# A change to a kernel

A Trainium2 kernel in raw Bass for eight cores. Each change is traced through the code before it is run; then its result is given, and at the end why.

## The inputs

From the reference program:

~~~python
kernel_name = 'mk_seq_postln_d1_jaxref_1024_14341f'
def setup_inputs(seed: int = 0):
    np.random.seed(seed)
    _w = jnp.asarray
    def _L0_attn_setup():
        import jax, jax.numpy as jnp
        import numpy as np
        B, S, H = (2, 8192, 1024)
        NUM_HEADS = 16
        HEAD_DIM = H // NUM_HEADS
        KERNEL = 7
        DILATION = 1
        SCALE = 1.0 / np.sqrt(HEAD_DIM)
        key = jax.random.key(seed)
        ks = jax.random.split(key, 9)
        init = 0.02
        return {'hidden_states': jax.random.normal(ks[0], (B, S, H), dtype=jnp.float32), 'w_q': jax.random.normal(ks[1], (H, H), dtype=jnp.float32) * init, 'b_q': jnp.zeros((H,), dtype=jnp.float32), 'w_k': jax.random.normal(ks[2], (H, H), dtype=jnp.float32) * init, 'b_k': jnp.zeros((H,), dtype=jnp.float32), 'w_v': jax.random.normal(ks[3], (H, H), dtype=jnp.float32) * init, 'b_v': jnp.zeros((H,), dtype=jnp.float32), 'w_o': jax.random.normal(ks[4], (H, H), dtype=jnp.float32) * init, 'b_o': jnp.zeros((H,), dtype=jnp.float32)}
    _L0_attn_in = _L0_attn_setup()
    def _L0_ffn_setup():
        import jax, jax.numpy as jnp
        import numpy as np
        B, T, C, E, K = (4, 4096, 1024, 8, 2)
        H = 4 * C
        key = jax.random.key(seed)
        ks = jax.random.split(key, 7)
        s = 0.02
        return {'x': jax.random.normal(ks[0], (B, T, C), jnp.float32), 'gate_w': jax.random.normal(ks[1], (C, E), jnp.float32) * s, 'gate_b': jnp.zeros((E,), jnp.float32), 'w1': jax.random.normal(ks[2], (E, C, H), jnp.float32) * s, 'b1': jnp.zeros((E, H), jnp.float32), 'w2': jax.random.normal(ks[3], (E, H, C), jnp.float32) * s, 'b2': jnp.zeros((E, C), jnp.float32)}
    _L0_ffn_in = _L0_ffn_setup()
    _d = {
        "L0_attn_hidden_states": _L0_attn_in["hidden_states"],
        "L0_attn_w_q": _L0_attn_in["w_q"],
        "L0_attn_b_q": _L0_attn_in["b_q"],
        "L0_attn_w_k": _L0_attn_in["w_k"],
        "L0_attn_b_k": _L0_attn_in["b_k"],
        "L0_attn_w_v": _L0_attn_in["w_v"],
        "L0_attn_b_v": _L0_attn_in["b_v"],
        "L0_attn_w_o": _L0_attn_in["w_o"],
        "L0_attn_b_o": _L0_attn_in["b_o"],
        "L0_ffn_gate_w": _L0_ffn_in["gate_w"],
        "L0_ffn_gate_b": _L0_ffn_in["gate_b"],
        "L0_ffn_w1": _L0_ffn_in["w1"],
        "L0_ffn_b1": _L0_ffn_in["b1"],
        "L0_ffn_w2": _L0_ffn_in["w2"],
        "L0_ffn_b2": _L0_ffn_in["b2"],
    }
    _x0 = _d["L0_attn_hidden_states"]
    _d["L0_attn_hidden_states"] = jax.random.normal(jax.random.fold_in(jax.random.key(seed), 1), (2, 8192, 1024), dtype=_x0.dtype)
    del _x0
    return _d
~~~

## The kernel

This version passes the check below. Parts that the changes do not touch are left out, as marked.

~~~python
import numpy as np
from contextlib import ExitStack
import concourse.bass as bass
import concourse.mybir as mybir
from concourse.bass_utils import run_bass_kernel_spmd
from concourse.alu_op_type import AluOpType
F32 = mybir.dt.float32
BF16 = mybir.dt.bfloat16
I32 = mybir.dt.int32
AF = mybir.ActivationFunctionType
AX = mybir.AxisListType
SEQ = 8192
D = 1024
CORE_T = 2048
NE = 8
HF = 4096
NG = 4
GCOLS = 1024
NEG = -1.0e30
BQ = 58
NBLK = 36
NSTEP = NBLK // 2
CHUNKS = ((0, 8), (8, 16), (16, 24), (24, 32), (32, 36))
WC = 470
OTR = 512
ENGS = ("pe", "act", "dve", "pool", "sp")
_DEC = {"pe": "tensor", "act": "scalar", "dve": "vector", "pool": "gpsimd", "sp": "sync"}
CAP = 576
ROWS = 2048
XROWS = NE * ROWS
XW = D + 16
ZW = 780
DMA_SEMS = ("sSET", "sSETp", "sXB0", "sXB1", "sXB2", "sXB3", "sWQA", "sWQB", "sWKA", "sWKB",
            "sWV", "sWO", "sXR0", "sXR1", "sXR2", "sXR3", "sZ",
            "sX1S0", "sX1S1", "sX1S2", "sX1S3", "sSC0", "sSC1", "sSC2", "sSC3", "sSC4", "sSC5", "sSC6", "sSC7",
            "sW1_0", "sW1_1", "sW1_2", "sW1_3", "sW2_0", "sW2_1", "sW2_2", "sW2_3",
            "sXG", "sB2", "sYS0", "sYS1", "sYS2", "sYS3", "sYS4", "sG0", "sG1", "sG2", "sG3", "sG4",
            "sRC", "sXL0", "sXL1", "sGA0", "sGA1", "sGB0", "sGB1",
            "sO0", "sO1")
class Prog:
    def __init__(self, nc, stack):
        self.nc = nc
        names = list(DMA_SEMS) + ["sPE", "sACT", "sDVE", "sPL"]
        self.h = {n: stack.enter_context(nc.semaphore(n)) for n in names}
        self.v = {n: 0 for n in names}
        self.q = {e: [] for e in ENGS}
        self.waited = {e: {n: 0 for n in names} for e in ENGS}
        self.floor = {n: 0 for n in names}
    def op(self, eng, fn, waits=(), inc=None, k=1):
        ev = None
        if inc is not None:
            self.v[inc] += k
            ev = (inc, self.v[inc])
        ws = tuple(w for w in waits if w is not None)
        self.q[eng].append((fn, ws, inc, k))
        return ev
    def last(self):
        return [(n, self.v[n]) for n in ("sPE", "sACT", "sDVE", "sPL")]
    def run(self):
        q = self.q
        self.q = {e: [] for e in ENGS}
        nc = self.nc
        for eng, engobj in (("pe", nc.tensor), ("act", nc.scalar), ("dve", nc.vector), ("pool", nc.gpsimd),
                            ("sp", nc.sync)):
            self.emit(eng, engobj, q[eng])
    def barrier(self):
        self.nc.all_engine_barrier()
        for n in self.v:
            if n not in DMA_SEMS:
                self.floor[n] = self.v[n]
    def emit(self, eng, engobj, ops):
        for fn, waits, incname, k in ops:
            for (sn, val) in waits:
                if val <= self.floor[sn]:
                    continue
                if self.waited[eng][sn] >= val:
                    continue
                engobj.wait_ge(self.h[sn], val)
                self.waited[eng][sn] = val
            inst = fn(engobj)
            if incname is not None:
                inst.then_inc(self.h[incname], k)
    def flush(self, name):
        q = self.q
        self.q = {e: [] for e in ENGS}
        with self.nc.Block(name) as blk:
            for eng in ENGS:
                ops = q[eng]
                if not ops:
                    continue
                def body(engobj, ops=ops, eng=eng):
                    self.emit(eng, engobj, ops)
                getattr(blk, _DEC[eng])(body)
        for n in self.v:
            if n not in DMA_SEMS:
                self.floor[n] = self.v[n]
def emit_experts(nc, p, S2, v, w1_ev):
    w1_d, w2_d, b2_d, xg_d, out_d = v["w1_d"], v["w2_d"], v["b2_d"], v["xg_d"], v["out_d"]
    id_bf, b1pc, eps = v["id_bf"], v["b1pc"], v["eps"]
    HC = CAP // 2
    sb2 = lambda n, s, d: S2.enter_context(nc.sbuf_tensor("m_" + n, s, d))
    ps2 = lambda n, s, d: S2.enter_context(nc.psum_tensor("m_" + n, s, d))
    TT = CAP // 128
    REM = CAP - TT * 128
    w1b = v["wA"]
    w2b = [sb2("w2b%d" % i, [128, 8 * D], BF16) for i in range(NG)]
    hT = sb2("hT", [128, 32 * CAP], BF16)
    xgs = sb2("xgs", [128, TT * D + 512], BF16)
    xgT = sb2("xgT", [128, 8 * CAP], BF16)
    zb = [sb2("z%d" % i, [128, D if i < TT else 512], F32) for i in range(TT + 1)]
    b2f = sb2("b2f", [128, D], F32)
    rec = sb2("rec", [128, (TT + 1) * 8], F32)
    dec = [sb2("dec%d" % i, [128, (TT + 1) * 3], F32) for i in range(2)]
    rix = [sb2("rix%d" % i, [128, TT + 1], I32) for i in range(2)]
    dtm = sb2("dtm", [128, (TT + 1) * 4], F32)
    fst = sb2("fst", [128, (TT + 1) * 20], F32)
    pH = [ps2("pH%d" % i, [128, 1024], F32) for i in range(2)]
    pY = [ps2("pY%d" % i, [128, 1024], F32) for i in range(2)]
    done = v["done"]
    def col(e_i, i, t, r0=0, r1=128):
        return dec[e_i % 2][r0:r1, i * (TT + 1) + t: i * (TT + 1) + t + 1]
    w2_ev, h_ev, relu_ev, y_ev, xg_ev, xt_ev, b2_ev, tr_ev, rec_ev, dec_ev = ({} for _ in range(10))
    g_ev, mix_ev, z_ev, ms_ev, ap_ev, st_ev = ({} for _ in range(6))
    limits = {}
    def limit(e, n):
        if n not in limits:
            limits[n] = e.to_reg(n)
        return limits[n]
    def load_w1(e_i, g):
        w1_ev[(e_i, g)] = p.op(
            "pool",
            lambda e: e.dma_start(
                w1b[g][:].rearrange("p (c n) -> p c n", c=8),
                w1_d.ap()[e_i, :, g * GCOLS:(g + 1) * GCOLS].rearrange("(c p) n -> p c n", p=128)),
            waits=[h_ev.get((e_i - 1, g * 8 + 7))] + ([xg_ev[0]] if e_i == 0 else []), inc="sW1_%d" % g, k=16)
    def load_w2(e_i, g):
        w2_ev[(e_i, g)] = p.op(
            "pool",
            lambda e: e.dma_start(
                w2b[g][:].rearrange("p (c n) -> p c n", c=8),
                w2_d.ap()[e_i, g * GCOLS:(g + 1) * GCOLS, :].rearrange("(c p) n -> p c n", p=128)),
            waits=[y_ev.get((e_i - 1, TT, g))] + (done if e_i == 0 else []), inc="sW2_%d" % g, k=16)
    def load_xg(e_i):
        p.op("sp",
             lambda e: e.dma_start(
                 xgs[:, 0:TT * D].bitcast(I32).rearrange("p (t n) -> p t n", t=TT),
                 xg_d.ap()[e_i * ROWS: e_i * ROWS + TT * 128, 0:D // 2].rearrange("(t p) n -> p t n", p=128)),
             waits=[tr_ev.get((e_i - 1, TT))] + (done if e_i == 0 else []), inc="sXG", k=16)
        for h in range(2):
            xg_ev[e_i] = p.op(
                "sp",
                lambda e, h=h: e.dma_start(
                    xgs[h * 64: h * 64 + REM, TT * D: TT * D + 512].bitcast(I32),
                    xg_d.ap()[e_i * ROWS + TT * 128: e_i * ROWS + CAP, h * 256: h * 256 + 256]),
                waits=(), inc="sXG", k=16)
    def load_rec(e_i):
        rb = rec[:].bitcast(I32)
        p.op("sp",
             lambda e: e.dma_start(
                 rb[:, 0:TT * 8].rearrange("p (t n) -> p t n", t=TT),
                 xg_d.ap()[e_i * ROWS: e_i * ROWS + TT * 128, D // 2:XW // 2].rearrange("(t p) n -> p t n", p=128)),
             waits=[dec_ev.get(e_i - 1)] + (done if e_i == 0 else []), inc="sRC", k=16)
        for h in range(2):
            rec_ev[e_i] = p.op(
                "sp",
                lambda e, h=h: e.dma_start(
                    rb[h * 64: h * 64 + REM, TT * 8: TT * 8 + 8],
                    xg_d.ap()[e_i * ROWS + TT * 128: e_i * ROWS + CAP, D // 2:XW // 2]),
                waits=(), inc="sRC", k=16)
    def decode(e_i):
# ... lines 171 to 174 left out
        ix = rix[e_i % 2]
        dv = lambda fn, waits: p.op("dve", fn, waits=waits, inc="sDVE")
        old = [ap_ev.get((e_i - 2, TT)), st_ev.get((e_i - 2, TT))] + (done if e_i == 0 else [])
        em = dv(lambda e: e.tensor_single_scalar(m, code, float(NE - e_i), AluOpType.is_equal),
# ... lines 179 to 190 left out
    def load_b2(e_i):
        b2_ev[e_i] = p.op("sp", lambda e: e.dma_start(b2f[:], b2_d.ap()[e_i:e_i + 1, :].to_broadcast([128, D])),
                          waits=[mix_ev.get((e_i - 1, i)) for i in (TT, TT - 1)] + (done if e_i == 0 else []), inc="sB2", k=16)
    def index(e_i, t):
        ix = rix[e_i % 2][:, t: t + 1]
        if t < TT:
            return out_d.ap(), ix, CORE_T - 1
        return out_d.ap().rearrange("r (h n) -> (r h) n", h=2), ix, 2 * CORE_T - 1
    def fetch(e_i, t):
        src, ix, top = index(e_i, t)
        g_ev[(e_i, t)] = p.op(
            "pool", lambda e: e.indirect_dma_start(
                zb[t][:], None, src, bass.IndirectOffsetOnAxis(ix, 0), bounds_check=limit(e, top), oob_is_err=False),
            waits=[dec_ev[e_i], zero_ev] + [st_ev.get((e_i - 1, i)) for i in range(TT + 1)], inc="sG%d" % t, k=16)
    def store(e_i, t):
        dst, ix, top = index(e_i, t)
        st_ev[(e_i, t)] = p.op(
            "pool", lambda e: e.indirect_dma_start(
                dst, bass.IndirectOffsetOnAxis(ix, 0), zb[t][:], None, bounds_check=limit(e, top), oob_is_err=False),
            waits=[ap_ev[(e_i, t)]], inc="sYS%d" % t, k=16)
    def mix(e_i, t):
        z = zb[t]
        parts = [(0, 128, 0, D)] if t < TT else [(h * 64, h * 64 + 64, h * 512, h * 512 + 512) for h in range(2)]
        for r0, r1, c0, c1 in parts:
            w = col(e_i, 0, t, r0, r1)
            mix_ev[(e_i, t)] = p.op(
                "dve", lambda e, w=w, r0=r0, r1=r1, c0=c0, c1=c1: e.scalar_tensor_tensor(
                    z[r0:r1, 0:c1 - c0], b2f[r0:r1, c0:c1], w, z[r0:r1, 0:c1 - c0], AluOpType.mult, AluOpType.add),
                waits=[g_ev[(e_i, t)], b2_ev[e_i]], inc="sDVE")
    def add_y(e_i, t):
        z, pb, n = zb[t], pY[t % 2], D if t < TT else 512
        c = lambda i, k=1, r0=0, r1=128: fst[r0:r1, t * 20 + i: t * 20 + i + k]
        w, s = col(e_i, 0, t), col(e_i, 1, t)
        dv = lambda fn, waits: p.op("dve", fn, waits=waits, inc="sDVE")
        a = z_ev[(e_i, t)] = dv(lambda e: e.scalar_tensor_tensor(z[:], pb[:, 0:n], w, z[:], AluOpType.mult, AluOpType.add),
                                [y_ev[(e_i, t, NG - 1)], mix_ev[(e_i, t)]])
        for q in range(n // 512):
            b = dv(lambda e, q=q: e.bn_stats(c(6 * q, 6), z[:, q * 512: q * 512 + 512]),
                   [a, ap_ev.get((e_i - 1, t))])
        m = dv(lambda e: e.bn_aggr(c(12, 2), c(0, 6 * (n // 512))), [b])
        if t < TT:
            ms_ev[(e_i, t)] = dv(lambda e: e.scalar_tensor_tensor(
                c(16), c(12), -1.0, s, AluOpType.mult, AluOpType.mult), [m])
        else:
            x1 = dv(lambda e: e.tensor_copy(c(6, 2, 0, 64), c(12, 2, 64, 128)), [m])
            x2 = dv(lambda e: e.tensor_copy(c(6, 2, 64, 128), c(12, 2, 0, 64)), [m])
            s2 = dv(lambda e: e.tensor_add(c(8, 2), c(12, 2), c(6, 2)), [x1, x2])
            d1 = dv(lambda e: e.tensor_sub(c(10), c(12), c(6)), [x1, x2])
            d2 = dv(lambda e: e.scalar_tensor_tensor(c(11), c(10), 0.5, c(10), AluOpType.mult, AluOpType.mult), [d1])
            dv(lambda e: e.tensor_add(c(13), c(9), c(11)), [s2, d2])
            ms_ev[(e_i, t)] = dv(lambda e: e.scalar_tensor_tensor(
                c(16), c(8), -0.5, s, AluOpType.mult, AluOpType.mult), [s2])
    def finish(e_i, t):
        z = zb[t]
        c = lambda i: fst[:, t * 20 + i: t * 20 + i + 1]
        s, o = col(e_i, 1, t), col(e_i, 2, t)
        ac = lambda fn, waits: p.op("act", fn, waits=waits, inc="sACT")
        l = ac(lambda e: e.activation(c(14), c(13), AF.Ln, scale=1.0 if t < TT else 0.5, bias=eps), [ms_ev[(e_i, t)]])
        r = ac(lambda e: e.activation(c(14), c(14), AF.Exp, scale=-0.5), [l])
        k = ac(lambda e: e.activation(c(15), c(14), AF.Identity, scale=s, bias=o), [r])
        b = ac(lambda e: e.activation(c(17), c(16), AF.Identity, scale=c(15)), [k])
        ap_ev[(e_i, t)] = ac(lambda e: e.activation(z[:], z[:], AF.Identity, scale=c(15), bias=c(17)), [b])
    def gather_T(e_i, tt):
        rows = 128 if tt < TT else REM
        bank = pH[tt % 2][:].bitcast(BF16)
        wt = [xg_ev[e_i], xt_ev.get((e_i, tt - 2))] + (done if e_i == 0 else [])
        if tt < 2:
            wt += [relu_ev.get((e_i - 1, 30 + tt)), h_ev.get((e_i - 1, 31))]
        for c in range(8):
            if tt < TT:
                src, idn, o = xgs[:, tt * D + c * 128: tt * D + c * 128 + 128], id_bf[:], c * 128
            else:
                h = c // 4
                src = xgs[h * 64: h * 64 + 64, TT * D + (c % 4) * 128: TT * D + (c % 4) * 128 + 128]
                idn = id_bf[h * 64: h * 64 + 64, h * 64: h * 64 + 64]
                o = h * D + (c % 4) * 128
            last = p.op(
                "pe",
                lambda e, src=src, idn=idn, o=o: e.transpose(bank[:, o: o + rows], src, idn),
                waits=wt if c == 0 else (), inc="sPE" if c == 7 else None)
        tr_ev[(e_i, tt)] = last
        dst = xgT[:].rearrange("p (c n) -> p c n", c=8)[:, :, tt * 128: tt * 128 + rows]
        if tt < TT:
            got = bank[:, 0:D].rearrange("p (c n) -> p c n", c=8)
        else:
            dst = dst.rearrange("p (h c) n -> p h c n", h=2)
            got = bank.rearrange("p (h c n) -> p h c n", h=2, c=8)[:, :, 0:4, 0:rows]
        xt_ev[(e_i, tt)] = p.op(
            "dve", lambda e: e.tensor_copy(dst, got),
            waits=[last, h_ev.get((e_i - 1, 31))], inc="sDVE")
    def up(e_i, j):
        g, b = j // 8, j % 2
        wm = [w1_ev[(e_i, g)]]
        if j >= 2:
            wm.append(relu_ev[(e_i, j - 2)])
        else:
            wm += [xt_ev[(e_i, tt)] for tt in range(TT + 1)]
        for k in range(8):
            for n in range(2):
                last = p.op(
                    "pe",
                    lambda e, k=k, n=n: e.matmul(
                        pH[b][:, n * 512: n * 512 + HC],
                        w1b[g][:, k * GCOLS + (j % 8) * 128: k * GCOLS + (j % 8) * 128 + 128],
                        xgT[:, k * CAP + n * HC: k * CAP + n * HC + HC],
                        start=(k == 0), stop=(k == 7)),
                    waits=wm if (k == 0 and n == 0) else (),
                    inc="sPE" if (k == 7 and n == 1) else None)
        h_ev[(e_i, j)] = last
        relu_ev[(e_i, j)] = p.op(
            "act",
            lambda e: e.activation(
                hT[:, j * CAP:(j + 1) * CAP].rearrange("p (n c) -> p n c", n=2),
                pH[b][:].rearrange("p (n c) -> p n c", n=2)[:, :, 0:HC],
                AF.Relu, bias=b1pc[:, e_i * 32 + j: e_i * 32 + j + 1], scale=1.0),
            waits=[last, y_ev.get((e_i - 1, TT, NG - 1))], inc="sACT")
    def down(e_i, t):
        pb = t % 2
        wm = [relu_ev[(e_i, 31)],
              z_ev.get((e_i, t - 2)) if t >= 2 else z_ev.get((e_i - 1, TT if t == 0 else TT - 1))]
        for j in range(32):
            g = j // 8
            w = (wm if j == 0 else []) + ([w2_ev[(e_i, g)]] if j % 8 == 0 else [])
            for fs in range(2):
                if t < TT:
                    out = pY[pb][:, fs * 512: fs * 512 + 512]
                    lhs = hT[:, j * CAP + t * 128: j * CAP + t * 128 + 128]
                else:
                    out = pY[pb][fs * 64: fs * 64 + REM, 0:512]
                    lhs = hT[:, j * CAP + t * 128: j * CAP + t * 128 + REM]
                last = p.op(
                    "pe",
                    lambda e, out=out, lhs=lhs, fs=fs, j=j, g=g: e.matmul(
                        out, lhs,
                        w2b[g][:, (j % 8) * D + fs * 512: (j % 8) * D + fs * 512 + 512],
                        start=(j == 0), stop=(j == 31)),
                    waits=w if fs == 0 else (),
                    inc="sPE" if (fs == 1 and j % 8 == 7) else None)
            if j % 8 == 7:
                y_ev[(e_i, t, g)] = last
    load_xg(0)
    load_rec(0)
    load_b2(0)
    for tt in range(TT + 1):
        gather_T(0, tt)
    for g in range(NG):
        if (0, g) not in w1_ev:
            load_w1(0, g)
    for z in zb:
        zero_ev = p.op("dve", lambda e, z=z: e.memset(z[:], 0.0), inc="sDVE")
    decode(0)
    load_w2(0, 0)
    for e_i in range(NE):
        nxt = e_i + 1 < NE
        if nxt:
            load_xg(e_i + 1)
            load_rec(e_i + 1)
        for j in range(32):
            up(e_i, j)
            if j == 3:
                if e_i > 0:
                    finish(e_i - 1, TT)
                    store(e_i - 1, TT)
                load_w2(e_i, 1)
                for t in range(TT + 1):
                    fetch(e_i, t)
                load_w2(e_i, 2)
                load_w2(e_i, 3)
            if nxt and j % 8 == 7:
                load_w1(e_i + 1, j // 8)
# ... lines 361 to 364 left out
        for t in range(TT):
            down(e_i, t)
            add_y(e_i, t)
            finish(e_i, t)
            store(e_i, t)
            if nxt:
                gather_T(e_i + 1, t)
                if t == 1:
                    decode(e_i + 1)
        if nxt:
            gather_T(e_i + 1, TT)
        down(e_i, TT)
        add_y(e_i, TT)
        if nxt:
            load_w2(e_i + 1, 0)
    finish(NE - 1, TT)
    store(NE - 1, TT)
    p.op("pool", lambda e: e.nop(), waits=[("sYS%d" % i, p.v["sYS%d" % i]) for i in range(TT + 1)])
    p.run()
    p.barrier()
def emit_combine(nc, p, x1_d, yd_d, out_d, slot, cw, scr, consts, name):
    with ExitStack() as S3:
        sb3 = lambda n, s, d: S3.enter_context(nc.sbuf_tensor(name + "_" + n, s, d))
        NB = 4
        xl = [sb3("x%d" % i, [128, D], F32) for i in range(NB)]
# ... lines 390 to 395 left out
        def fetch(t):
            b, par = t % NB, t % 2
            w = [ap_ev.get(t - NB), r2_ev.get(t - NB)]
            xl_ev[t] = p.op("sp", lambda e: e.dma_start(xl[b][:], x1_d.ap()[t * 128: t * 128 + 128, :]),
                            waits=w + [xl_ev.get(t - 2)], inc="sXL%d" % par, k=16)
            ga_ev[t] = p.op("pool", lambda e: e.indirect_dma_start(
                ya[b][:], None, yd_d.ap(),
                bass.IndirectOffsetOnAxis(slot[:, 2 * t: 2 * t + 1], 0)),
                waits=w + [ga_ev.get(t - 2)], inc="sGA%d" % par, k=16)
            gb_ev[t] = p.op("pool", lambda e: e.indirect_dma_start(
                yb[b][:], None, yd_d.ap(),
                bass.IndirectOffsetOnAxis(slot[:, 2 * t + 1: 2 * t + 2], 0)),
# ... lines 408 to 410 left out
        for t in range(16):
# ... lines 412 to 438 left out
            so_ev[t] = p.op("sp", lambda e, par=par, t=t: e.dma_start(
                out_d.ap()[t * 128: t * 128 + 128, :], og[par][:]),
                waits=[ap_ev[t]], inc="sO%d" % par, k=16)
        p.op("sp", lambda e: e.nop(), waits=[("sO0", p.v["sO0"]), ("sO1", p.v["sO1"])])
        p.flush(name)
def emit_general(nc, p, v):
    w1_d, w2_d, b2_d, b1_d = v["w1_d"], v["w2_d"], v["b2_d"], v["b1pc_d"]
    xg_d, yg_d, cnts, id_bf, cnt_d = (v[n] for n in ("xg_d", "yg_d", "cnts", "id_bf", "cnt_d"))
    why = "a count of at most ROWS tokens"
    most = nc.values_load(cnts[0:1, 8:9], min_val=0, max_val=ROWS, skip_runtime_bounds_check_because=why)
    with nc.If(most > CAP):
        with ExitStack() as S4:
            sb4 = lambda n, s, d: S4.enter_context(nc.sbuf_tensor("g_" + n, s, d))
            ps4 = lambda n, s, d: S4.enter_context(nc.psum_tensor("g_" + n, s, d))
            sem = lambda n: S4.enter_context(nc.semaphore("g" + n))
# ... lines 454 to 478 left out
            for t in range(16):
# ... lines 480 to 485 left out
                nc.gpsimd.wait_ge(fG, 48 + 48 * t)
            nc.sync.dma_start(cnt_d.ap(), cnts[0:1, 0:NE]).then_inc(fX, 16)
            nc.sync.wait_ge(fX, 16)
            nc.all_engine_barrier()
# ... lines 490 to 492 left out
            with nc.Fori(0, NE) as ex:
# ... lines 494 to 501 left out
                with nc.If(n_e > 0):
                    with nc.Fori(0, ROWS // 128) as i:
                        r0 = ex * ROWS + i * 128
                        nc.sync.dma_start(xs[:].bitcast(I32), xg_d.ap()[bass.ds(r0, 128), :]).then_inc(fX, 16)
                        nc.sync.dma_start(b2f[:], b2_d.ap()[bass.ds(ex, 1), :].to_broadcast([128, D])).then_inc(fX, 16)
                        nc.sync.dma_start(b1[:], b1_d.ap()[:, bass.ds(ex * 32, 32)]).then_inc(fX, 16)
# ... lines 508 to 557 left out
                        nc.sync.wait_ge(fD, 1)
                        nc.sync.dma_start(yg_d.ap()[bass.ds(r0, 128), :], ys[:]).then_inc(fS, 16)
                        nc.sync.wait_ge(fS, 16)
                        nc.all_engine_barrier()
# ... lines 562 to 565 left out
def row0(b):
    return BQ * b if b < NBLK - 1 else CORE_T + 6 - 64
class Attn:
    def __init__(self, p, v, sb, ps):
        self.p, self.v = p, v
        self.xb = [sb("xb%d" % i, [128, D], BF16) for i in range(4)]
        self.xT = [sb("xT%d" % i, [128, 8 * WC], BF16) for i in range(2)]
        self.qkT = [[sb("%sT%d" % (n, i), [128, 8 * WC], BF16) for i in range(2)] for n in ("q", "k")]
        self.vw = [sb("vw%d" % i, [128, 512], BF16) for i in range(6)]
        self.smx = sb("smx", [128, D], F32)
        self.pb = [sb("pb%d" % i, [128, D], BF16) for i in range(2)]
        self.pT = sb("pT", [128, D], BF16)
        self.osb = [sb("osb%d" % i, [128, D], BF16) for i in range(2)]
        self.oT = sb("oT", [128, 8 * OTR], BF16)
        self.rtab = sb("rtab", [128, 16 * 8], F32)
        self.bow = sb("bow", [128, D], BF16)
        self.bof = sb("bof", [128, D], F32)
        self.boh = sb("boh", [128, D], BF16)
        self.xr = [sb("xr%d" % i, [128, D], F32) for i in range(4)]
        self.x1b = [sb("x1b%d" % i, [128, XW], BF16) for i in range(8)]
        self.x1T = [sb("x1T%d" % i, [128, D], BF16) for i in range(2)]
        self.mx = [sb("mx%d" % i, [128, 16], F32) for i in range(2)]
        self.sm = [sb("sm%d" % i, [128, 16], F32) for i in range(2)]
        self.st = [sb("st%d" % i, [128, 20], F32) for i in range(4)]
        self.lgs = sb("lgs", [128, 16 * NE], F32)
        self.rw = sb("rw", [128, 8 * 32], F32)
        self.rs = sb("rs", [128, 6 * 4], F32)
        self.rank8 = sb("rank8", [128, 32], F32)
        self.msk = sb("msk", [128, 16 * NE], BF16)
        self.msum = sb("msum", [128, NE], BF16)
        self.pS = ps("pS", [128, 1024], F32)
        self.pO = ps("pO", [128, 1024], F32)
        self.pj = [ps("pj%d" % i, [128, 512], F32) for i in range(2)]
        self.tr = [ps("tr%d" % i, [128, D], BF16) for i in range(2)]
        self.pj_free, self.tr_free = [None, None], [None, None]
        self.npj = self.ntr = 0
        (self.xb_ev, self.xtr, self.xte, self.qk_pe, self.qk_ev, self.v_pe, self.v_ev, self.s_pe, self.sub_ev,
         self.exp_ev, self.rc_ev, self.t_pe, self.pt_ev, self.av_pe, self.no_ev, self.ot_pe, self.ot_ev,
         self.op_pe, self.xr_ev, self.xa_ev, self.ap_ev, self.xs_ev, self.cb_ev, self.x1_pe, self.x1_ev,
         self.g_pe, self.lg_ev, self.sc_ev, self.mx_ev, self.sm_ev, self.bn_ev) = ({} for _ in range(31))
        self.rt_ev = None
        self.rp_ev = None
        self.tiles = []
        for c, (b0, b1) in enumerate(CHUNKS):
            r, end = row0(b0), row0(b1 - 1) + 64
            i = 0
            while r < end:
                n = min(128, end - r)
                self.tiles.append((c, i, r, n))
                r, i = r + n, i + 1
    def pj_bank(self):
        self.npj += 1
        return (self.npj - 1) % 2
    def tr_bank(self):
        self.ntr += 1
        return (self.ntr - 1) % 2
    def cols(self, c):
        b0, b1 = CHUNKS[c]
        return row0(b1 - 1) + 64 - row0(b0)
    def chunk_of(self, b):
        return [c for c, (b0, b1) in enumerate(CHUNKS) if b0 <= b < b1][0]
    def load_x(self, n):
        c, i, r, rows = self.tiles[n]
        b = n % 4
        self.xb_ev[n] = self.p.op(
            "pool", lambda e: e.dma_start(self.xb[b][0:rows, :], self.v["xh_d"].ap()[r:r + rows, :]),
            waits=[self.xtr.get(n - 4)], inc="sXB%d" % b, k=16)
# ... lines 633 to 655 left out
        wt = self.v["wA"][w]
# ... lines 657 to 677 left out
        wt = self.v["wA"][2]
# ... lines 679 to 724 left out
    def exps(self, u):
        self.exp_ev[u] = self.p.op(
            "act", lambda e: e.activation(self.pb[u % 2][:], self.smx[:], AF.Exp),
            waits=[self.sub_ev[u], self.t_pe.get(u - 2), self.sm_ev.get(u - 2)], inc="sACT")
    def sums(self, u):
        sm = self.sm[u % 2]
        s = self.sm_ev[u] = self.p.op(
            "dve", lambda e: e.reduce_sum(sm[:], self.pb[u % 2][:].rearrange("p (h w) -> p h w", h=16),
                                          axis=AX.X),
            waits=[self.exp_ev[u], self.no_ev.get(u - 2)], inc="sDVE")
        self.rc_ev[u] = self.p.op("dve", lambda e: e.reciprocal(sm[:], sm[:]), waits=[s], inc="sDVE")
    def p_trans(self, u):
        k = self.tr_bank()
        for d in range(8):
            ev = self.p.op(
                "pe", lambda e, d=d: e.transpose(self.tr[k][:, d * 128: d * 128 + 128],
                                                 self.pb[u % 2][:, d * 128: d * 128 + 128],
                                                 self.v["id_bf"][:]),
                waits=[self.exp_ev[u], self.tr_free[k]] if d == 0 else (), inc="sPE" if d == 7 else None)
        self.t_pe[u] = ev
        self.pt_ev[u] = self.tr_free[k] = self.p.op(
            "act", lambda e: e.copy(self.pT[:], self.tr[k][:]),
            waits=[ev, self.av_pe.get(u - 1)], inc="sACT")
# ... lines 748 to 789 left out
        first = segs[0][0]
# ... lines 791 to 801 left out
    def value_bias(self):
        p, v = self.p, self.v
        for f in range(2):
            k = self.pj_bank()
            for part in range(2):
                for d in range(8):
                    ev = p.op(
                        "pe", lambda e, d=d, part=part, k=k, f=f: e.matmul(
                            self.pj[k][:], v["bvw"][part][:, d * 128: d * 128 + 128],
                            v["wA"][3][:, d * D + f * 512: d * D + f * 512 + 512],
                            start=(part == 0 and d == 0), stop=(part == 1 and d == 7)),
                        waits=[self.pj_free[k], v["w_ev"][3], v["bvw_ev"]] if (d == 0 and part == 0) else (),
                        inc="sPE" if (d == 7 and part == 1) else None)
            self.bo_ev = self.pj_free[k] = p.op(
                "dve", lambda e, k=k, f=f: e.tensor_add(v["bo"][:, f * 512: f * 512 + 512], self.pj[k][:],
                                                        v["bo"][:, f * 512: f * 512 + 512]),
                waits=[ev, v["ev_setup"]], inc="sDVE")
        dv = lambda fn, waits: p.op("dve", fn, waits=waits, inc="sDVE")
        h = dv(lambda e: e.tensor_copy(self.boh[:], v["bo"][:]), [self.bo_ev])
        r = dv(lambda e: e.tensor_sub(self.bof[:], v["bo"][:], self.boh[:]), [h])
# ... lines 822 to 827 left out
    def load_res(self, t):
        b = t % 4
        self.xr_ev[t] = self.p.op(
            "sp", lambda e: e.dma_start(self.xr[b][:], self.v["xh_d"].ap()[t * 128 + 3: t * 128 + 131, :]),
            waits=[self.xs_ev.get(t - 4), self.cb_ev.get(t - 4)], inc="sXR%d" % b, k=16)
    def o_proj(self, t, halves=(0, 1)):
# ... lines 834 to 836 left out
        wt = self.v["wA"][3]
        step = ((128 * t + 127) // BQ) // 2
        bn = []
        for f in halves:
            k = self.pj_bank()
            for d in range(8):
                ev = p.op(
                    "pe", lambda e, d=d, f=f, k=k: e.matmul(
                        self.pj[k][:], self.oT[:, d * OTR + (t * 128) % OTR: d * OTR + (t * 128) % OTR + 128],
                        wt[:, d * D + f * 512: d * D + f * 512 + 512], start=(d == 0), stop=False),
                    waits=[self.pj_free[k], self.ot_ev[step], self.v["w_ev"][3]] if d == 0 else ())
            ev = p.op(
                "pe", lambda e, f=f, k=k: e.matmul(
# ... lines 850 to 859 left out
        self.bn_ev[t] = bn[-1]
    def norm(self, t, cast):
        p = self.p
        b, st = t % 4, self.st[t % 4]
# ... lines 864 to 911 left out
    def route_masks(self, t0, n):
        p = self.p
        dv = lambda fn, w: p.op("dve", fn, waits=w, inc="sDVE")
        g3 = lambda ap: ap.rearrange("p (g e) -> p g e", e=NE)
        rw = [g3(self.rw[:, i * 32: i * 32 + n * NE]) for i in range(8)]
# ... lines 917 to 962 left out
    def route_slots(self, t0, n):
        p = self.p
        dv = lambda fn, w: p.op("dve", fn, waits=w, inc="sDVE")
        g3 = lambda ap: ap.rearrange("p (g e) -> p g e", e=NE)
        rw = [g3(self.rw[:, i * 32: i * 32 + n * NE]) for i in range(8)]
        rs = [self.rs[:, i * 4: i * 4 + n] for i in range(6)]
        sl = self.v["slot"][:].rearrange("p (t k) -> p t k", k=2)
        pos = g3(self.pj[self.rk][:, 0:n * NE])
        f = dv(lambda e: e.tensor_mul(rw[6], pos, rw[1]), [self.rp_ev])
        e = self.pj_free[self.rk] = dv(lambda e: e.tensor_mul(rw[7], pos, rw[4]), [self.rp_ev])
        f = dv(lambda e: e.reduce_max(sl[:, t0:t0 + n, 0], rw[6], axis=AX.X), [f])
        s_ev = dv(lambda e: e.reduce_max(sl[:, t0:t0 + n, 1], rw[7], axis=AX.X), [e, f])
        rec = self.rtab[:].rearrange("p (t n) -> p t n", n=8)
        g_ev = dv(lambda e: e.tensor_tensor(rec[:, t0:t0 + n, 4], sl[:, t0:t0 + n, 0], sl[:, t0:t0 + n, 1],
                                            AluOpType.is_gt), [s_ev])
        for t in range(t0, t0 + n):
# ... lines 979 to 981 left out
            for q in range(2):
                self.sc_ev[t] = p.op(
                    "pool", lambda e, t=t, q=q, x1b=x1b: e.indirect_dma_start(
                        self.v["xg_d"].ap(),
                        bass.IndirectOffsetOnAxis(self.v["slot"][:, 2 * t + q: 2 * t + q + 1], 0), x1b[:].bitcast(I32), None),
                    waits=[r_ev, self.cb_ev[t], self.v["z_done"][0]], inc="sSC%d" % (t % 8), k=16)
        self.rt_ev = r_ev
        for g in range(n):
            self.ms_ev = dv(lambda e, g=g: e.tensor_add(self.msum[:], self.msum[:],
                                                        self.msk[:, (t0 + g) * NE:(t0 + g + 1) * NE]),
                            [self.rp_ev, self.ms_ev])
    def counts(self):
        p = self.p
        k = self.pj_bank()
        cnts = self.v["cnts"]
        ev = p.op("pe", lambda e: e.matmul(self.pj[k][:, 0:8], self.v["rt"][:, 128:256], self.msum[:],
                                           start=True, stop=True), waits=[self.ms_ev, self.pj_free[k]], inc="sPE")
        f = p.op("dve", lambda e: e.tensor_sub(self.rw[:, 0:8], self.pj[k][:, 0:8], self.v["consts"][:, 12:20]),
                 waits=[ev, self.rt_ev], inc="sDVE")
        p.op("dve", lambda e: e.tensor_copy(cnts[:, 0:8], self.rw[:, 0:8]), waits=[f], inc="sDVE")
        c = p.op("dve", lambda e: e.reduce_max(self.rs[:, 0:1], self.rw[:, 0:8], axis=AX.X),
                 waits=[f], inc="sDVE")
        p.op("dve", lambda e: e.tensor_copy(cnts[:, 8:9], self.rs[:, 0:1]), waits=[c], inc="sDVE")
def emit_attention(p, v, sb, ps):
    a = Attn(p, v, sb, ps)
    w_ev = v["w_ev"]
    wA = v["wA"]
    def load_w(key, i, src, sem, c0, c1):
        w_ev[key] = p.op("pool", lambda e: e.dma_start(
            wA[i][:].rearrange("p (c n) -> p c n", c=8)[:, :, c0:c1],
            src.ap().rearrange("(c p) n -> p c n", p=128)[:, :, c0:c1]), inc=sem, k=16)
    a.ms_ev = p.op("dve", lambda e: e.tensor_scalar(a.msum[:], v["consts"][:, 12:20], 1.0 / 128, None, AluOpType.mult),
                   waits=[v["ev_setup"]], inc="sDVE")
    a.rt_ev = None
    for n in range(4):
        a.load_x(n)
    load_w((0, 0), 0, v["wq_d"], "sWQA", 0, 512)
    load_w((0, 1), 0, v["wq_d"], "sWQB", 512, 1024)
    for n in range(4):
        a.x_trans(n)
    for n in range(4, 8):
        a.load_x(n)
    load_w((1, 0), 1, v["wk_d"], "sWKA", 0, 512)
    load_w((1, 1), 1, v["wk_d"], "sWKB", 512, 1024)
    load_w(2, 2, v["wv_d"], "sWV", 0, 1024)
    load_w(3, 3, v["wo_d"], "sWO", 0, 1024)
# ... lines 1028 to 1043 left out
    for c, w0, s0, s1 in ((1, 1, 0, 2), (2, 0, 3, 6), (3, 0, 7, 10), (4, 0, 11, 12)):
        units = [(c, w, j) for w in range(w0, 2) for j in range(8)]
        for i, x in enumerate(units):
            fill.setdefault(s0 + i * (s1 - s0 + 1) // len(units), []).append(x)
    avail = {}
    for t in range(16):
        avail.setdefault(((128 * t + 127) // BQ) // 2 + 1, []).append(t)
    xts = {2: list(range(8, 12)), 6: list(range(12, 16)), 10: list(range(16, len(a.tiles)))}
    groups = {3: (0, 4), 7: (4, 4), 11: (8, 4)}
    done_op, masks, ranks = [], None, None
    nres = 0
    for u in range(NSTEP - 1):
# ... lines 1056 to 1068 left out
        for t in done_op:
            a.norm(t, "pool")
        f = fill.get(u, [])
        for x in f[:2]:
# ... lines 1073 to 1092 left out
        done_op = avail.get(u, [])
        for n in xts.get(u, [])[2:]:
            a.x_trans(n)
        for n in xts.get(u, []):
            if n + 4 < len(a.tiles):
                a.load_x(n + 4)
        while nres < 16 and nres < len(a.op_pe) + 3:
            a.load_res(nres)
            nres += 1
        if 1 <= u <= 4:
            for ex in (2 * u - 2, 2 * u - 1):
                zero_list(p, v, ex)
        if u == 12:
            for g in range(2):
                v["w1_ev"][(0, g)] = p.op(
                    "pool", lambda e, g=g: e.dma_start(
                        wA[g][:].rearrange("p (c n) -> p c n", c=8),
                        v["w1_d"].ap()[0, :, g * GCOLS:(g + 1) * GCOLS].rearrange("(c p) n -> p c n", p=128)),
                    waits=[a.qk_pe[(4, g, 7)]], inc="sW1_%d" % g, k=16)
        if u == 15:
            v["w1_ev"][(0, 2)] = p.op(
                "pool", lambda e: e.dma_start(
                    wA[2][:].rearrange("p (c n) -> p c n", c=8),
                    v["w1_d"].ap()[0, :, 2 * GCOLS:3 * GCOLS].rearrange("(c p) n -> p c n", p=128)),
                waits=[a.v_pe[NBLK - 1]], inc="sW1_2", k=16)
    u = NSTEP - 1
# ... lines 1119 to 1140 left out
    a.route_slots(14, 2)
    a.counts()
    v["done"] += p.last() + [("sSC%d" % i, p.v["sSC%d" % i]) for i in range(8)] + [
        ("sX1S%d" % i, p.v["sX1S%d" % i]) for i in range(4)]
    p.run()
def zero_lists(p, v, a):
    z = p.op("dve", lambda e: e.memset(v["zz"][:], 0), inc="sDVE")
    v["z_done"].append(z)
    tab = a.rtab[:].rearrange("p (t n) -> p t n", n=8)
    m = p.op("dve", lambda e: e.memset(a.rtab[:], 0.0), inc="sDVE")
    a.rt_ev = p.op("dve", lambda e: e.tensor_single_scalar(tab[:, :, 0], v["tokf"], 1.0, AluOpType.add),
                   waits=[m, v["ev_setup"]], inc="sDVE")
def zero_list(p, v, ex):
    zdst = v["xg_d"].ap()[ex * ROWS: ex * ROWS + CAP, :].rearrange("r n -> (r n)").rearrange(
        "(p r c) -> p r c", p=128, c=ZW)
    v["z_done"][0] = p.op("sp", lambda e: e.dma_start(
        zdst, v["zz"][:].unsqueeze(1).to_broadcast([128, CAP * XW // 2 // 128 // ZW, ZW])),
        waits=[v["z_done"][0]], inc="sZ", k=16)
def build_nc():
    nc = bass.Bass("TRN2", target_bir_lowering=False)
    xh_d = nc.dram_tensor("xh", [CORE_T + 6, D], F32, kind="ExternalInput")
    wq_d = nc.dram_tensor("wq", [D, D], F32, kind="ExternalInput")
    wk_d = nc.dram_tensor("wk", [D, D], F32, kind="ExternalInput")
    wv_d = nc.dram_tensor("wv", [D, D], F32, kind="ExternalInput")
    wo_d = nc.dram_tensor("wo", [D, D], F32, kind="ExternalInput")
    w1_d = nc.dram_tensor("w1", [NE, D, HF], F32, kind="ExternalInput")
    w2_d = nc.dram_tensor("w2", [NE, HF, D], F32, kind="ExternalInput")
    gw_d = nc.dram_tensor("gw_r", [128, NE * 8], F32, kind="ExternalInput")
    b1pc_d = nc.dram_tensor("b1_pc", [128, NE * 32], F32, kind="ExternalInput")
    bqk_d = nc.dram_tensor("bqk_pc", [128, 16], F32, kind="ExternalInput")
    bv_d = nc.dram_tensor("bv_pc", [128, 8], F32, kind="ExternalInput")
    bo_d = nc.dram_tensor("bo", [1, D], F32, kind="ExternalInput")
    gb_d = nc.dram_tensor("gb", [1, NE], F32, kind="ExternalInput")
    b2_d = nc.dram_tensor("b2", [NE, D], F32, kind="ExternalInput")
    rt_d = nc.dram_tensor("rt", [128, 256], F32, kind="ExternalInput")
    masks_d = nc.dram_tensor("masks", [128, 3 * 64], F32, kind="ExternalInput")
    consts_d = nc.dram_tensor("consts", [128, 44], F32, kind="ExternalInput")
    ident_d = nc.dram_tensor("ident", [128, 128], F32, kind="ExternalInput")
    out_d = nc.dram_tensor("out", [CORE_T, D], F32, kind="ExternalOutput")
    xg_d = nc.dram_tensor("xg", [XROWS, XW // 2], I32)
    yg_d = nc.dram_tensor("yg", [XROWS, D], F32)
    x1_d = nc.dram_tensor("x1d", [CORE_T, D], F32)
    cnt_d = nc.dram_tensor("cntd", [1, NE], I32)
    with ExitStack() as S0:
        sbp = lambda n, s, d: S0.enter_context(nc.sbuf_tensor("s_" + n, s, d))
        p = Prog(nc, S0)
        id_bf = sbp("id_bf", [128, 128], BF16)
        consts = sbp("consts", [128, 44], F32)
        b1pc = sbp("b1pc", [128, NE * 32], F32)
        slot = sbp("slot", [128, 32], I32)
        cw = sbp("cw", [128, 32], F32)
        cnts = sbp("cnts", [128, 16], I32)
        scr = sbp("scr", [128, 16], F32)
        eps, neg, tokf, half = consts[:, 0:1], consts[:, 1:2], consts[:, 24:40], consts[:, 40:41]
        w_ev, w1_ev, done = {}, {}, []
        with ExitStack() as SW:
            wA = [SW.enter_context(nc.sbuf_tensor("s_wA%d" % i, [128, 8 * D], BF16)) for i in range(4)]
            with ExitStack() as SA:
                sb = lambda n, s, d: SA.enter_context(nc.sbuf_tensor("a_" + n, s, d))
                ps = lambda n, s, d: SA.enter_context(nc.psum_tensor("a_" + n, s, d))
                masks = sb("masks", [128, 3 * 64], F32)
                bqk = sb("bqk", [128, 16], F32)
                bv = sb("bv", [128, 8], F32)
                bo = sb("bo", [128, D], F32)
                gb = sb("gb", [128, NE], F32)
                gwb = sb("gwb", [128, NE * 8], BF16)
                rt = sb("rt", [128, 256], BF16)
                zz = sb("zz", [128, ZW], I32)
                for dst, src in ((bqk[:], bqk_d.ap()), (masks[:], masks_d.ap()), (consts[:], consts_d.ap()),
# ... lines 1210 to 1212 left out
                                 (b1pc[:], b1pc_d.ap())):
                    ev_setup = p.op("sp", lambda e, dst=dst, src=src: e.dma_start(dst, src), inc="sSET", k=16)
                for dst, src in ((id_bf[:], ident_d.ap()), (gwb[:], gw_d.ap()), (rt[:], rt_d.ap())):
                    ev_setup_p = p.op("pool", lambda e, dst=dst, src=src: e.dma_start(dst, src),
                                      inc="sSETp", k=16)
                bvr = sb("bvr", [128, 8], F32)
# ... lines 1219 to 1225 left out
                emit_attention(p, locals(), sb, ps)
            with ExitStack() as S2:
                emit_experts(nc, p, S2, locals(), w1_ev)
        emit_general(nc, p, locals())
        p.op("sp", lambda e: e.nop(), waits=[("sO0", p.v["sO0"]), ("sO1", p.v["sO1"])])
        p.flush("fin")
    return nc
def _make_masks(chunk):
    i = np.arange(128)[:, None]
    w = np.arange(64)[None, :]
    band = np.abs(w - i % 64) <= 3
    first = band & ((w >= 3) | (i >= 64)) if chunk == 0 else band
    last = band & ((w <= 60) | (i < 64)) if chunk == 3 else band
    return np.concatenate([np.where(m, 0.0, NEG) for m in (first, band, last)], axis=1).astype(np.float32)
# ... lines 1240 to 1268 left out
        r0 = batch * SEQ + chunk * CORE_T
# ... lines 1270 to 1284 left out
~~~

## The check

Each version is built for the chip and then run in the instruction-level simulator with its race detector on. The run must end, and the outputs must be finite and agree with the reference within bounds. A version can fail by a data race, a semaphore race, a deadlock, NaN or inf, wrong values, a read of memory that it has not written, or a refusal by the build. The simulator fills memory that was never written with NaN and refuses most reads of bytes that still belong to an earlier tile. The race detector takes semaphore waits and drains, with what follows from them, as order. Queue order serves between TensorE's matmuls and transposes, except in the row-tile case below; on another engine it does not order a compute instruction's write after an earlier compute instruction's read, whatever the distance. It also counts as data races, when nothing orders them, two engines on one PSUM bank and 32-partition quadrant, reads included; two matmuls from different row tiles of one tiling mode into one bank and quadrant; and two Pool instructions in which different Q7 cores both read or both write the same 16 partitions, the cores being counted from each operand's start partition. A wait on an engine's compute instruction covers its earlier compute instructions. Most reads of SBUF or PSUM bytes last written under another tensor's name are refused, padding included.

## Change 1, to the kernel above

~~~diff
--- before.py
+++ after.py
@@ -27,6 +27,7 @@
 _DEC = {"pe": "tensor", "act": "scalar", "dve": "vector", "pool": "gpsimd", "sp": "sync"}
 CAP = 576
 ROWS = 2048
+WIDTHS = (576, 544, 512)
 XROWS = NE * ROWS
 XW = D + 16
 ZW = 780
@@ -34,9 +35,12 @@
             "sWV", "sWO", "sXR0", "sXR1", "sXR2", "sXR3", "sZ",
             "sX1S0", "sX1S1", "sX1S2", "sX1S3", "sSC0", "sSC1", "sSC2", "sSC3", "sSC4", "sSC5", "sSC6", "sSC7",
             "sW1_0", "sW1_1", "sW1_2", "sW1_3", "sW2_0", "sW2_1", "sW2_2", "sW2_3",
-            "sXG", "sB2", "sYS0", "sYS1", "sYS2", "sYS3", "sYS4", "sG0", "sG1", "sG2", "sG3", "sG4",
+            "sXG", "sPC", "sWC", "sB2", "sYS0", "sYS1", "sYS2", "sYS3", "sYS4", "sG0", "sG1", "sG2", "sG3", "sG4",
             "sRC", "sXL0", "sXL1", "sGA0", "sGA1", "sGB0", "sGB1",
             "sO0", "sO1")
+class Fork:
+    def __init__(self, count, cols, ops, mode):
+        self.count, self.cols, self.ops, self.mode = count, cols, ops, mode
 class Prog:
     def __init__(self, nc, stack):
         self.nc = nc
@@ -70,6 +74,9 @@
                 self.floor[n] = self.v[n]
     def emit(self, eng, engobj, ops):
         for fn, waits, incname, k in ops:
+            if isinstance(fn, Fork):
+                self.fork(eng, engobj, fn, 0)
+                continue
             for (sn, val) in waits:
                 if val <= self.floor[sn]:
                     continue
@@ -80,6 +87,18 @@
             inst = fn(engobj)
             if incname is not None:
                 inst.then_inc(self.h[incname], k)
+    def fork(self, eng, engobj, f, i):
+        was = dict(self.waited[eng])
+        if i + 1 == len(f.cols):
+            f.mode["cols"] = f.cols[i]
+            self.emit(eng, engobj, f.ops)
+            return
+        with engobj.If(f.count[0] > f.cols[i + 1]):
+            f.mode["cols"] = f.cols[i]
+            self.emit(eng, engobj, f.ops)
+        self.waited[eng] = was
+        with engobj.Else():
+            self.fork(eng, engobj, f, i + 1)
     def flush(self, name):
         q = self.q
         self.q = {e: [] for e in ENGS}
@@ -117,6 +136,15 @@
     pH = [ps2("pH%d" % i, [128, 1024], F32) for i in range(2)]
     pY = [ps2("pY%d" % i, [128, 1024], F32) for i in range(2)]
     done = v["done"]
+    mode = {"cols": CAP}
+    rows_of = [[] for _ in range(NE)]
+    def counts():
+        def fn(e):
+            for i in range(NE):
+                rows_of[i].append(nc.values_load(
+                    v["cnts"][0:1, i:i + 1], engines=[mybir.EngineType.PE], min_val=0, max_val=ROWS,
+                    skip_runtime_bounds_check_because="a count of at most ROWS tokens"))
+        p.op("pe", fn, waits=[v["cnt_ev"][0]])
     def col(e_i, i, t, r0=0, r1=128):
         return dec[e_i % 2][r0:r1, i * (TT + 1) + t: i * (TT + 1) + t + 1]
     w2_ev, h_ev, relu_ev, y_ev, xg_ev, xt_ev, b2_ev, tr_ev, rec_ev, dec_ev = ({} for _ in range(10))
@@ -134,6 +162,14 @@
                 w1_d.ap()[e_i, :, g * GCOLS:(g + 1) * GCOLS].rearrange("(c p) n -> p c n", p=128)),
             waits=[h_ev.get((e_i - 1, g * 8 + 7))] + ([xg_ev[0]] if e_i == 0 else []), inc="sW1_%d" % g, k=16)
     def load_w2(e_i, g):
+        if (e_i, g) in v["cast"]:
+            w2_ev[(e_i, g)] = p.op(
+                "sp",
+                lambda e: e.dma_start(
+                    w2b[g][:].rearrange("p (c n) -> p c n", c=8),
+                    v["wc_d"].ap()[v["cast"][(e_i, g)]].rearrange("(c p) n -> p c n", p=128)),
+                waits=[("sPC", p.v["sPC"]), y_ev.get((e_i - 1, TT, g))], inc="sWC", k=16)
+            return
         w2_ev[(e_i, g)] = p.op(
             "pool",
             lambda e: e.dma_start(
@@ -290,9 +326,9 @@
                 last = p.op(
                     "pe",
                     lambda e, k=k, n=n: e.matmul(
-                        pH[b][:, n * 512: n * 512 + HC],
+                        pH[b][:, n * 512: n * 512 + (HC if n == 0 else mode["cols"] - HC)],
                         w1b[g][:, k * GCOLS + (j % 8) * 128: k * GCOLS + (j % 8) * 128 + 128],
-                        xgT[:, k * CAP + n * HC: k * CAP + n * HC + HC],
+                        xgT[:, k * CAP + n * HC: k * CAP + (HC if n == 0 else mode["cols"])],
                         start=(k == 0), stop=(k == 7)),
                     waits=wm if (k == 0 and n == 0) else (),
                     inc="sPE" if (k == 7 and n == 1) else None)
@@ -318,16 +354,22 @@
                 else:
                     out = pY[pb][fs * 64: fs * 64 + REM, 0:512]
                     lhs = hT[:, j * CAP + t * 128: j * CAP + t * 128 + REM]
+                def fn(e, out=out, lhs=lhs, fs=fs, j=j, g=g):
+                    n, full = 512, t < TT or mode["cols"] > TT * 128
+                    if not full:
+                        if fs == 0 or j % 8 != 7:
+                            return None
+                        n = REM
+                    return e.matmul(
+                        out[:, 0:n], lhs, w2b[g][:, (j % 8) * D + fs * 512: (j % 8) * D + fs * 512 + n],
+                        start=(j == 0 or not full), stop=(j == 31 or not full))
                 last = p.op(
-                    "pe",
-                    lambda e, out=out, lhs=lhs, fs=fs, j=j, g=g: e.matmul(
-                        out, lhs,
-                        w2b[g][:, (j % 8) * D + fs * 512: (j % 8) * D + fs * 512 + 512],
-                        start=(j == 0), stop=(j == 31)),
+                    "pe", fn,
                     waits=w if fs == 0 else (),
                     inc="sPE" if (fs == 1 and j % 8 == 7) else None)
             if j % 8 == 7:
                 y_ev[(e_i, t, g)] = last
+    counts()
     load_xg(0)
     load_rec(0)
     load_b2(0)
@@ -345,6 +387,7 @@
         if nxt:
             load_xg(e_i + 1)
             load_rec(e_i + 1)
+        first = len(p.q["pe"])
         for j in range(32):
             up(e_i, j)
             if j == 3:
@@ -374,6 +417,7 @@
         if nxt:
             gather_T(e_i + 1, TT)
         down(e_i, TT)
+        p.q["pe"][first:] = [(Fork(rows_of[e_i], WIDTHS, p.q["pe"][first:], mode), (), None, 1)]
         add_y(e_i, TT)
         if nxt:
             load_w2(e_i + 1, 0)
@@ -998,7 +1042,8 @@
                                            start=True, stop=True), waits=[self.ms_ev, self.pj_free[k]], inc="sPE")
         f = p.op("dve", lambda e: e.tensor_sub(self.rw[:, 0:8], self.pj[k][:, 0:8], self.v["consts"][:, 12:20]),
                  waits=[ev, self.rt_ev], inc="sDVE")
-        p.op("dve", lambda e: e.tensor_copy(cnts[:, 0:8], self.rw[:, 0:8]), waits=[f], inc="sDVE")
+        self.v["cnt_ev"].append(p.op(
+            "dve", lambda e: e.tensor_copy(cnts[:, 0:8], self.rw[:, 0:8]), waits=[f], inc="sDVE"))
         c = p.op("dve", lambda e: e.reduce_max(self.rs[:, 0:1], self.rw[:, 0:8], axis=AX.X),
                  waits=[f], inc="sDVE")
         p.op("dve", lambda e: e.tensor_copy(cnts[:, 8:9], self.rs[:, 0:1]), waits=[c], inc="sDVE")
@@ -1012,6 +1057,12 @@
             src.ap().rearrange("(c p) n -> p c n", p=128)[:, :, c0:c1]), inc=sem, k=16)
     a.ms_ev = p.op("dve", lambda e: e.tensor_scalar(a.msum[:], v["consts"][:, 12:20], 1.0 / 128, None, AluOpType.mult),
                    waits=[v["ev_setup"]], inc="sDVE")
+    def cast_w2(e_i, g, h):
+        i = v["cast"].setdefault((e_i, g), len(v["cast"]))
+        r0 = h * GCOLS // 2
+        p.op("pool", lambda e: e.dma_start(
+            v["wc_d"].ap()[i, r0:r0 + GCOLS // 2, :],
+            v["w2_d"].ap()[e_i, g * GCOLS + r0:g * GCOLS + r0 + GCOLS // 2, :]), inc="sPC", k=16)
     a.rt_ev = None
     for n in range(4):
         a.load_x(n)
@@ -1102,6 +1153,8 @@
         if 1 <= u <= 4:
             for ex in (2 * u - 2, 2 * u - 1):
                 zero_list(p, v, ex)
+        if u < 12:
+            cast_w2(1 + u // 2, 3, u % 2)
         if u == 12:
             for g in range(2):
                 v["w1_ev"][(0, g)] = p.op(
@@ -1179,6 +1232,7 @@
     out_d = nc.dram_tensor("out", [CORE_T, D], F32, kind="ExternalOutput")
     xg_d = nc.dram_tensor("xg", [XROWS, XW // 2], I32)
     yg_d = nc.dram_tensor("yg", [XROWS, D], F32)
+    wc_d = nc.dram_tensor("wc", [6, GCOLS, D], BF16)
     x1_d = nc.dram_tensor("x1d", [CORE_T, D], F32)
     cnt_d = nc.dram_tensor("cntd", [1, NE], I32)
     with ExitStack() as S0:
@@ -1190,9 +1244,10 @@
         slot = sbp("slot", [128, 32], I32)
         cw = sbp("cw", [128, 32], F32)
         cnts = sbp("cnts", [128, 16], I32)
+        cnt_ev = []
         scr = sbp("scr", [128, 16], F32)
         eps, neg, tokf, half = consts[:, 0:1], consts[:, 1:2], consts[:, 24:40], consts[:, 40:41]
-        w_ev, w1_ev, done = {}, {}, []
+        w_ev, w1_ev, cast, done = {}, {}, {}, []
         with ExitStack() as SW:
             wA = [SW.enter_context(nc.sbuf_tensor("s_wA%d" % i, [128, 8 * D], BF16)) for i in range(4)]
             with ExitStack() as SA:
~~~

### Trace

1. Diff in order.
   - `WIDTHS = (576, 544, 512)`; semaphores `sPC` and `sWC`; class `Fork`.
   - `emit` and `fork`: PE work is emitted once per width, under `If`/`Else`.
   - `counts()` loads eight values from `cnts` on PE.
   - `load_w2` takes some groups from DRAM `wc` on SP.
   - `up`: the n=1 matmul covers `mode["cols"] - HC` columns of `pH[b]` and `xgT`.
   - `down` for t=TT shrinks to one 64-column matmul per group at cols 512.
   - PE operations from `first` onward are wrapped for each expert.
   - `cnt_ev` records the write of `cnts`; `cast_w2` makes twelve Pool DMAs into `wc`.

2. Count load. `p.op("pe", fn, waits=[v["cnt_ev"][0]])` waits for the DVE `tensor_copy(cnts[:, 0:8], ...)`, the only earlier write of those bytes. The later copy writes column 8 only. `fn` returns None and `inc` is None, so `then_inc` is not reached. Both functions get `locals()` of `build_nc`, which hold the same list. This closes on that wait.

3. Does `wc` get read before it is written? `cast_w2(1 + u // 2, 3, u % 2)` for u=0..11 fills indices 0..5 with both row halves: (1,3) to (6,3). `sPC` ends at 12*16 = 192. `load_w2` waits on `p.v["sPC"]` = 192, the full total, so shared in-flight increments cannot mislead it. An f32 to bf16 cast issued from Pool is what the Trainium skill's DMA page requires. The SP copy has bf16 on both sides, so it needs no cast.

4. `sWC` goes 16, 32, ... 96. The load for (2,3) waits on `y_ev[(1, 3's group at TT)]`, a PE increment that comes after PE waited for `sWC` 16. Only one load is in flight at a time. In the SP queue it stands behind `load_xg(e+1)` and `load_rec(e+1)`, which wait on transposes and a decode issued in the previous expert's trip. Nothing there depends on this load, so there is no cycle in the printed lines.

5. Fork bookkeeping. `was = dict(self.waited[eng])` is taken before the branch and restored for the Else, so each branch emits its own waits. After the Fork, `waited` is that of the last branch. Do the branches wait for the same set? Waits are emitted before `fn`, whatever `fn` returns, so yes. Increments: when `down` is not full, `fn` returns None except at fs=1, j%8=7, exactly where `inc="sPE"` stands. Each branch therefore gives four increments for t=TT, and `sPE` totals agree across widths.

6. `down` at cols 512, t=4. The output is `pY[0][64:128, 0:64]`, with lhs 64 columns of `hT` at j*576+512 and rhs 64 columns. `start` and `stop` are both true. `add_y` then reads `pY[0][:, 0:512]`. The unwritten part was last written by `down(e, 2)` under the same name, bank 0, and is finite if its inputs are. `y_ev` orders the DVE read. With a count of at most 512, slots 512..575 hold no token; the lines of `decode` that give their weights and indices are left out. The stale accumulator is not by itself a read of foreign bytes.

7. `up` at the three widths, HC=288. The n=0 matmul writes `pH[b][:, 0:288]`. The n=1 matmul writes from column 512: to 800 at width 576, to 768 at 544, to 736 at 512. The `xgT` operand is equally long: 288, 256, 224. Shapes agree.

8. Who reads those columns? The ReLU is unchanged: `pH[b][:].rearrange("p (n c) -> p n c", n=2)[:, :, 0:HC]`. It reads columns 512:800 at every width. At width 544 columns 768:800 are not written by this trip; at 512, columns 736:800 are not.

9. Could an earlier write under the name `pH` cover them? Before `up(0, 0)` only `gather_T(0, tt)` touched `pH`. For tt<4 it writes bf16 columns 0:1024, which are fp32 columns 0:512. For tt=4, in `pH[0]`, h=1 writes at o = 1024, 1152, 1280, 1408, 64 wide each, so it ends at bf16 1472, fp32 736. Columns 736:800 of `pH[0]` are untouched, and so is all of the second bank of `pH[1]`. `emit_experts` has no memset on `pH`; the memset loop is over `zb`. Of the lines left out there, four follow the j loop and the others are in `decode`.

10. What do the bytes hold? Attention's PSUM tensors take eight banks: `pS` 2, `pO` 2, `pj` 2, `tr` 2 with one 2 KiB bank each. The experts' `pH` and `pY` take eight again. The bytes therefore hold data under an `a_` name or were never written. The check refuses either, or they read as NaN.

11. Is a narrow branch really taken for expert 0? The branch is `count > 544`, else `count > 512`. Each core routes 2048 tokens to 2 of 8 experts, 512 on average, and the gate bias is zero. A count above 544 for expert 0 on all eight cores is very improbable. If one core has at most 544, `up(0, 0)` leaves `pH[0][:, 768:800]` unwritten and the first ReLU reads it. Later experts would see stale `pH` columns from earlier wide trips, harmless for padding, but expert 0 comes first.

12. Would a wrong value or NaN come sooner? The ReLU of expert 0, j=0, is the first consumer of the gap, ahead of `hT`, the dummy matmul and `add_y`. NaN would reach `pY` only afterwards. No race was found: the ReLU waits on `last`, and the next write of `pH[b]` waits on `relu_ev`.

13. Weighing. Cast loads, semaphores and branch accounting close. The ReLU's full-width read of PSUM columns that the narrowed matmul no longer writes stays open, and expert 0 meets it at once. The forecast is a refused read of bytes unwritten under `m_pH`; NaN is second should the read be let through.

Verdict before the run: it reads memory that it has not written, or goes out of bounds (chance of passing: 7 in 100).

### Result

The version read memory that it had not written, or went out of bounds.

~~~text
RuntimeError: Attempt to read data for psum tensor m_pH0 (id: 7) accessed memory that's potentially conflicting with
  - a_pS (line 1255, 
~~~

## Trying a fix

Steps 8 to 11 found this fault. `m_pH0` is `pH[0]`, first read at full width by the ReLU of `up(0, 0)`; `a_pS` is attention's `pS`, whose name still owns unwritten columns there. The message is cut after line 1255. The first use of each `pH` must write all 576 columns.

~~~diff
--- before.py
+++ after.py
@@ -317,4 +317,5 @@
     def up(e_i, j):
         g, b = j // 8, j % 2
+        top = lambda: CAP if e_i == 0 and j < 2 else mode["cols"]
         wm = [w1_ev[(e_i, g)]]
         if j >= 2:
@@ -327,7 +328,7 @@
                     "pe",
                     lambda e, k=k, n=n: e.matmul(
-                        pH[b][:, n * 512: n * 512 + (HC if n == 0 else mode["cols"] - HC)],
+                        pH[b][:, n * 512: n * 512 + (HC if n == 0 else top() - HC)],
                         w1b[g][:, k * GCOLS + (j % 8) * 128: k * GCOLS + (j % 8) * 128 + 128],
-                        xgT[:, k * CAP + n * HC: k * CAP + (HC if n == 0 else mode["cols"])],
+                        xgT[:, k * CAP + n * HC: k * CAP + (HC if n == 0 else top())],
                         start=(k == 0), stop=(k == 7)),
                     waits=wm if (k == 0 and n == 0) else (),
~~~

`up(0, 0)` and `up(0, 1)` now write columns 0:288 and 512:800 of both `pH` tensors in every arm. Later narrow passes leave finite data under the same name, used for padding only. No wait, increment or allocation changes, and `xgT` is fully transposed before these reads. The main risk is a hidden fault behind the first: how the check treats the branches, or the partly stale `pY[0]` in the short `down`. Chance of passing: 80 in 100.

The patched version passed the check.

The run confirms that the full-width first trips end the refusal, and that nothing else in the change is refused. Which arms ran is not printed; with 64 counts that average 512, the short `down` with its partly stale `pY[0]` very likely ran too. No chip ran it. The patch cures the fault: the bytes are computed before they are read. It gives up narrowing in `up(0, 0)` and `up(0, 1)`. "The first use of each `pH` must write all 576 columns" is too strong: any earlier write of the missing columns under that tensor's name would do.

## Why change 1 failed

The deciding rule is the check's refusal of bytes last written under another tensor's name, padding included; a value that no stored row uses is no excuse. Before the change, the second matmul of `up` was always 288 columns wide and covered all that the ReLU reads in the second bank.

On a chip, likely only the checker objects. The surplus columns are slots past the count, and each `hT` column feeds only its own output row in `down`. That padding rows are never stored rests on left-out lines of `decode`. Not run.

The trace in hindsight. Steps 8 to 10 decided it, and they hold, as do 192 for `sPC` and four `sPE` increments for the last tile at each width. Step 11 guessed from an average of 512 that some core takes a narrow branch; the refusal bears that out, without naming the core or width. Step 6 left padding weights and indices to unseen lines of `decode`. The patched version keeps the cast loads, the branches, the shared `sWC` and the small matmul, which settles steps 2 to 5 and the stale accumulator of step 6 for the check.

To carry over. When a matmul's output is narrowed, in one arm of a branch or outright, compare its shortest extent with every unchanged reader of that PSUM tensor, and find who wrote the remaining columns under that name before the first read.
